# A change to a kernel

A Trainium2 kernel in raw Bass. Each change is traced through the code before it is run; then its result is given, and at the end why.

## The inputs

From the reference program:

~~~python
kernel_name = 'mk_lm_tower_d2_tok_ids768_r4_0ce7c9'
~~~

The reference program's inputs, by name, type and shape:

~~~text
x: int32 [4, 1024]
L0_tok_weight: float32 [192, 50257]
L0_attn_W_qkv: float32 [12, 16, 48]
L0_attn_b_qkv: float32 [12, 48]
L0_attn_W_out: float32 [192, 192]
L0_attn_b_out: float32 [192]
L0_ffn_router_w: float32 [192, 8]
L0_ffn_router_b: float32 [8]
L0_ffn_w1: float32 [8, 192, 512]
L0_ffn_w2: float32 [8, 192, 512]
L0_ffn_w3: float32 [8, 512, 192]
L1_attn_w_qkv: float32 [576, 192]
L1_attn_b_qkv: float32 [576]
L1_attn_w_proj: float32 [192, 192]
L1_attn_b_proj: float32 [192]
L1_attn_projection: float32 [64, 16]
L1_ffn_w_router: float32 [8, 192]
L1_ffn_expert_bias: float32 [8]
L1_ffn_Wg: float32 [8, 384, 192]
L1_ffn_Wu: float32 [8, 384, 192]
L1_ffn_Wd: float32 [8, 192, 384]
L1_ffn_sg: float32 [384, 192]
L1_ffn_su: float32 [384, 192]
L1_ffn_sd: float32 [192, 384]
~~~

## The kernel

This version passes the check below. Parts that the changes do not touch are left out, as marked.

~~~python
from contextlib import ExitStack, contextmanager
import numpy as np
import concourse.bass as bass
from concourse import mybir
F32 = mybir.dt.float32
BF16 = mybir.dt.bfloat16
I32 = mybir.dt.int32
U32 = mybir.dt.uint32
ALU = mybir.AluOpType
ACT = mybir.ActivationFunctionType
AX = mybir.AxisListType
P = 128
D = 192
DB = D - P
B, S = 4, 1024
T = B * S
NT = T // P
CT = 4
CHUNK = CT * P
TB = S // P
H, HD = 12, 16
GH = 4
NG = H // GH
GD = GH * HD
E = 8
EPS = 1e-5
SCALE0 = float(D) ** -0.5
PARTS = 3
Q_STACK = (0, 0, 1, 1, 0, 2)
K_STACK = (0, 1, 0, 1, 2, 0)
SK = len(Q_STACK) * HD
# ... lines 32 to 39 stand in the diff
    taken = []
    def new_sem(name, start=START):
        taken.append(nc.alloc_semaphore(name))
        if start:
            nc.sync.sem_inc(taken[-1], start)
        return taken[-1]
    yield new_sem
    nc.clear_and_free_semaphores(taken)
    nc.all_engine_barrier()
class Chain:
    def __init__(self, eng, sem, per_turn=0, turn=0):
        self.eng, self.sem, self.base, self.n, self.per_turn = eng, sem, turn * per_turn, 0, per_turn
    def __call__(self, ins):
        self.n += 1
        ins.then_inc(self.sem, 1)
        self.eng.wait_ge(self.sem, START + self.base + self.n)
def sems(new_sem, names):
    return {n: new_sem(n) for n in names.split()}
def layer_norm_stats(nc, dve, link, tiles, stats, mv, var_eps, var_ready):
    dve.nop(nofuse=True)
    for j, tile in enumerate(tiles):
        last = nc.vector.bn_stats(stats[:, j, :], tile)
    link(last)
    dve.nop(nofuse=True)
    for j in range(len(tiles)):
        last = nc.vector.bn_aggr(mv[:, j, :], stats[:, j, :])
    link(last)
    nc.vector.tensor_scalar(var_eps, mv[:, :, 1], EPS, None, ALU.add).then_inc(var_ready, 1)
# ... lines 68 to 74 left out
        last = nc.vector.tensor_scalar(normed[:, j, :], tile, mv[:, j, 0:1], tmp[:, j:j + 1],
                                       ALU.subtract, ALU.mult)
    return last
def pipeline(eng, turns, start, step, finish):
    start()
    step((0, 0), None, (1, 0))
    with eng.Fori(0, turns - 1) as i:
        step((1, i), (0, i), (0, i + 1))
        step((0, i + 1), (1, i), (1, i + 1))
    step((1, turns - 1), (0, turns - 1), None)
    finish()
def load_stacks(eng, s, b, g):
    for which, (stack, order) in enumerate(((s.q_stack, Q_STACK), (s.k_stack, K_STACK))):
        for k, part in enumerate(order):
            src = s.qk_parts[which, part, bass.ds(b * D + g * GD, GD), :]
            eng.dma_start(stack[k * HD:(k + 1) * HD, g, :, :],
                          src.rearrange("(s r) t -> r s t", r=HD)).then_inc(s.loaded[g], 16)
def embed_and_project(nc, a, s):
    with ExitStack() as ctx:
        new_sem = ctx.enter_context(semaphores(nc))
        def sb(name, shape, dt=F32):
            return ctx.enter_context(nc.sbuf_tensor("ep_" + name, shape, dt))
        h, v_nat, ps = s.h, s.v_nat, s.psum
        ids = sb("ids", [P, NT], I32)
        w_a = sb("w_a", [P, 2, P])
        w_b = sb("w_b", [DB, P])
        wv_a = sb("wv_a", [P, D])
        wv_b = sb("wv_b", [DB + 1, D])
        bias = sb("bias", [P, 3])
# ... lines 104 to 115 left out
        two = {n: [new_sem(f"ep_{n}{u}") for u in range(2)] for n in
               ("var", "std", "xn", "xt_ps", "xt", "v_ps", "high", "middle", "low", "sent")}
# ... lines 118 to 122 left out
        def _(pool):
# ... lines 124 to 129 left out
            for chunk in range(-GATHERED_AHEAD, NT // CT):
                for t in range((chunk + GATHERED_AHEAD) * CT, min((chunk + GATHERED_AHEAD + 1) * CT, NT)):
                    if t >= TB:
                        pool.wait_ge(gathered[t % TB], 16 * (t // TB))
                    pool.indirect_dma_start(out=h[:, t, :], out_offset=None, in_=a["table"],
                                            in_offset=bass.IndirectOffsetOnAxis(ap=ids[:, t:t + 1], axis=0)
# ... lines 136 to 160 left out
        def _(dve):
            nc.vector.memset(xt_b[DB:DB + 1, :, :], 1.0).then_inc(m["ep_ones"], 1)
            def tiles_of(u, k):
                return [h[:, k * TB + (u * CT + j), :] for j in range(CT)]
            def chain(u, k):
# ... lines 166 to 186 left out
            def step(this, prev, nxt):
# ... lines 188 to 203 left out
        def _(act):
# ... lines 205 to 217 left out
            def step(this, prev, nxt):
                u, k = this
                for r in range(3):
# ... lines 221 to 224 left out
                    nc.scalar.activation(parts[:, u, r, 0, :], ps[:, PS_QK + r, :], ACT.Identity,
                                         bias=bias[:, r:r + 1]).then_inc(two["high"][u], 1)
# ... lines 227 to 230 left out
            def finish():
                for u in range(2):
                    act.wait_ge(two["sent"][u], START + 64)
                load_stacks(act, s, 0, 0)
            pipeline(act, B, start, step, finish)
        @block.tensor
        def _(pe):
# ... lines 238 to 240 left out
            def transpose(u, k, prev):
                pe.wait_ge(two["xn"][u], START + k + 1)
                if prev:
                    pe.wait_ge(two["xt"][prev[0]], START + 2 * (prev[1] + 1))
# ... lines 245 to 248 left out
            def step(this, prev, nxt):
                u, k = this
                pe.wait_ge(two["xt"][u], START + 2 * (k + 1))
                for r in range(3):
                    if prev:
                        pe.wait_ge(two["high"][prev[0]], START + 3 * prev[1] + r + 1)
# ... lines 255 to 270 left out
def softmax_attention(nc, s):
    with ExitStack() as ctx:
        new_sem = ctx.enter_context(semaphores(nc))
        def sb(name, shape, dt=F32):
            return ctx.enter_context(nc.sbuf_tensor("sa_" + name, shape, dt))
        ps, v_nat, attn = s.psum, s.v_nat, s.attn
# ... lines 277 to 282 left out
        qst, kst, loaded = s.q_stack, s.k_stack, s.loaded
# ... lines 284 to 290 left out
        max_dram = nc.dram_tensor("max_rows_dram", [NG, GH * TB, P], BF16, kind="Internal").ap()
        def per_group(name):
            return [new_sem(f"sa_{name}{g}") for g in range(NG)]
        max_stored, max_loaded, v_ready = map(per_group, ("max_stored", "max_loaded", "v_ready"))
        scores_done, exp_done, pv_done, max_done = map(per_group, ("scores_done", "exp_done", "pv_done", "max_done"))
# ... lines 296 to 303 stand in the diff
        nc.all_engine_barrier()
        block = ctx.enter_context(nc.Block())
        def max_units(g, first, last):
            return [("max", g, k // (2 * TB), k // 2 % TB, k % 2) for k in range(first, last)]
        UNITS = GH * TB * 2
        AHEAD = 5
        PER = UNITS // STEPS
        before = max_units(0, 0, UNITS) + [("rows", 0, 0), ("rows", 0, 1)] + max_units(1, 0, AHEAD * PER)
# ... lines 312 to 334 left out
        place = {last: {u: n for n, u in enumerate(order(last))} for last in (False, True)}
# ... lines 336 to 347 left out
        def _(sp):
            for g in range(1, NG):
                load_stacks(sp, s, 0, g)
# ... lines 351 to 360 stand in the diff
                        n1, b1 = ((g + 1) % NG, b + (g + 1) // NG)
                        for half in range(2):
                            r, k = uses(b, place[last][("rows", n1, half)])
                            sp.wait_ge(ring_free[r], START + k + 1)
                            sp.nop(nofuse=True)
                        load_max(sp, n1, b1)
                    if not last:
# ... lines 368 to 374 stand in the diff
            pool.wait_ge(v_init, START + 1)
            nc.gpsimd.memset(v_ext[:, :, :, :, HD:HD + 1], 1.0).then_inc(v_init, 1)
            pool.wait_ge(v_init, START + 2)
            nc.gpsimd.memset(kst[SK:SK + 1, :, :, :], 1.0).then_inc(ones_row, 1)
            pool.wait_ge(ones_row, START + 1)
            with pool.Fori(0, B) as b:
# ... lines 381 to 386 left out
        def _(dve):
            def consume(b, n, unit, r, k):
# ... lines 389 to 395 left out
                elif kind == "rows":
                    nc.vector.tensor_scalar(max_rows[:, g, unit[2], :], slot[0:HD, 0:P], -1.0, None,
                                            ALU.mult).then_inc(ring_free[r], 1)
                else:
# ... lines 400 to 403 left out
                    dst = attn[:, bass.ds(b * TB + half * IT, IT), g * GD:(g + 1) * GD]
                    nc.vector.tensor_tensor(dst.rearrange("p i (s d) -> p i s d", s=GH), heads[:, :, :, 0:HD],
                                            inv[:, half].unsqueeze(3).to_broadcast([P, IT, GH, HD]),
                                            ALU.mult).then_inc(ring_free[r], 1)
            def combine(g, turn, n):
                for i in range(n - SLOTS + 1, n + 1):
                    r, k = turn(i)
# ... lines 411 to 417 stand in the diff
                consume(0, n, unit, n % SLOTS, n // SLOTS)
            def sequence(b, last):
                units = order(last)
                newest = {unit[1]: max(i for i, u in enumerate(units[:n]) if u[:2] == ("max", unit[1]))
                          for n, unit in enumerate(units) if unit[0] == "rows"}
                combine_at = {g: min(last_max + SLOTS, place[last][("rows", g, 0)]) for g, last_max in newest.items()}
# ... lines 424 to 433 left out
        def _(act):
            def exps(b, g, st):
# ... lines 436 to 446 left out
            def copy_out(b, g, half, last):
                act.wait_ge(pv_done[g], START + STEPS * b + TB * (half + 1))
# ... lines 449 to 466 left out
        def _(pe):
# ... lines 468 to 507 left out
            for n, unit in enumerate(before):
                if unit[0] == "max" and unit[2:] == (0, 0, 0):
                    pe.wait_ge(loaded[unit[1]], START + 16 * LOADS)
# ... lines 511 to 517 left out
            def sequence(b, last):
                n = 0
                for g in range(NG):
                    for st in range(STEPS):
# ... lines 522 to 525 left out
                        for what in ORDER:
# ... lines 527 to 532 left out
                            elif left:
                                unit = left.pop(0)
                                ug = unit[1]
                                if unit[2:] == (0, 0, 0):
                                    pe.wait_ge(loaded[ug], START + 16 * LOADS * ((b if ug > g else b + 1) + 1))
# ... lines 538 to 545 left out
def close_attention(nc, a, s, layer):
    with ExitStack() as ctx:
        new_sem = ctx.enter_context(semaphores(nc))
        def sb(name, shape, dt=F32):
            return ctx.enter_context(nc.sbuf_tensor(f"ca{layer}_" + name, shape, dt))
        h, attn, ps = s.h, s.attn, s.psum
        router = a[f"w{layer}_router"]
        RB = router.shape[0] - P
        wo_a = sb("wo_a", [P, D])
        wo_b = sb("wo_b", [DB + 1, D])
        wr_a = sb("wr_a", [P, E])
        wr_b = sb("wr_b", [RB, E])
        rows = sb("rows", [P, 2, CT, D])
        rows_ta = sb("rows_ta", [P, 2, CHUNK])
        rows_tb = sb("rows_tb", [DB + 1, 2, CHUNK])
        x2 = sb("x2", [P, 2, CT, D])
        x2_ta = sb("x2_ta", [P, 2, CHUNK])
        x2_tb = sb("x2_tb", [DB + 1, 2, CHUNK])
        stats = sb("stats", [P, 2, CT, 6])
        mv = sb("mv", [P, 2, CT, 2])
        var_eps = sb("var_eps", [P, 2, CT])
        std = sb("std", [P, 2, CT])
        tmp = sb("tmp", [P, 2, CT])
        weights, ones, chain = (new_sem(f"ca{layer}_{n}") for n in ("weights", "ones", "chain"))
        two = {n: [new_sem(f"ca{layer}_{n}{u}") for u in range(2)] for n in
               ("rows", "rows_ps", "rows_act", "out_ps", "var", "std", "x2", "x2_ps", "x2_act", "x2_dve",
                "logits_ps", "logits", "kept", "added")}
# ... lines 573 to 578 stand in the diff
                             (wr_a[:], router[0:P, :]), (wr_b[:], router[P:, :])):
# ... lines 580 to 590 stand in the diff
                pool.wait_ge(two["rows_ps"][u], START + k)
                pool.nop(nofuse=True)
                nc.gpsimd.tensor_copy(rows[:, u], attn[:, tiles_of((u, k)), :]).then_inc(two["rows"][u], 1)
                pool.wait_ge(two["rows"][u], START + k + 1)
            def keep(u, k):
                pool.wait_ge(two["x2"][u], START + k + 1)
                pool.nop(nofuse=True)
                nc.gpsimd.tensor_copy(attn[:, tiles_of((u, k)), :], x2[:, u]).then_inc(two["kept"][u], 1)
# ... lines 599 to 607 stand in the diff
            nc.vector.memset(x2_tb[DB:DB + 1, :, :], 1.0).then_inc(ones, 1)
            def copy_x2(u, k):
                dve.wait_ge(two["x2_ps"][u], START + k + 1)
                dve.wait_ge(two["logits_ps"][u], START + k)
# ... lines 612 to 617 left out
            def step(this, prev, nxt):
                u, k = this
                link = Chain(dve, chain, 7, 2 * k + u)
                for half in range(2):
                    dve.wait_ge(two["out_ps"][u], START + 2 * k + half + 1)
                    tiles = h[:, tiles_of(this, 2 * half, 2), :]
                    nc.vector.tensor_tensor(tiles, tiles, ps[:, PS_O + half, 0:2 * D].rearrange(
                        "p (t d) -> p t d", d=D), ALU.add).then_inc(two["added"][u], 1)
                if prev:
                    copy_x2(*prev)
                dve.wait_ge(two["added"][u], START + 2 * k + 2)
                tiles = [h[:, k * TB + (u * CT + j), :] for j in range(CT)]
# ... lines 630 to 636 stand in the diff
                    copy_logits(*prev)
            def finish():
                copy_x2(1, B - 1)
                copy_logits(1, B - 1)
            pipeline(dve, B, lambda: None, step, finish)
        @block.scalar
        def _(act):
# ... lines 644 to 652 left out
            def step(this, prev, nxt):
# ... lines 654 to 660 left out
            def start():
                act.wait_ge(ones, START + 2)
# ... lines 663 to 665 left out
        def _(pe):
            pe.wait_ge(weights, START + 64)
            pe.wait_ge(ones, START + 2)
# ... lines 669 to 678 left out
            def transpose_x2(u, k):
                pe.wait_ge(two["x2"][u], START + k + 1)
                pe.wait_ge(*before(two["x2_act"], u, k))
                pe.wait_ge(*before(two["x2_dve"], u, k))
                transposes(x2[:, u], PS_XA, PS_XB).then_inc(two["x2_ps"][u], 1)
# ... lines 684 to 703 left out
            def step(this, prev, nxt):
# ... lines 705 to 711 left out
            def finish():
                transpose_x2(1, B - 1)
                compute_logits(1, B - 1)
            pipeline(pe, B, lambda: transpose_rows(0, 0), step, finish)
def blocks_of(k):
    n = k * NT + E - 1
    return n + n % 2
def route(nc, a, s, layer, k_top):
    with ExitStack() as ctx:
        new_sem = ctx.enter_context(semaphores(nc))
# ... lines 722 to 727 stand in the diff
        all_ones = sb("all_ones", [P, P])
        expert_i = sb("expert_i", [P, E], I32)
        block_i = sb("block_i", [P, NBLK], I32)
        expert_f = sb("expert_f", [P, E])
        block_f = sb("block_f", [P, NBLK])
        bias = sb("bias", [P, E])
        top = sb("top", [P, NT])
        shifted = sb("shifted", [P, NT, E])
        exps = sb("exps", [P, NT, E])
# ... lines 737 to 745 stand in the diff
        count_i = sb("count_i", [P, E], I32)
        n_blocks = sb("n_blocks", [P, E])
        end_block = sb("end_block", [P, E])
        start_row = sb("start_row", [P, E])
# ... lines 750 to 760 stand in the diff
        def _(sp):
            if layer == 1:
                sp.dma_start(bias[:], a["b1_expert"]).then_inc(m["bias"], 16)
        @block.gpsimd
# ... lines 765 to 770 stand in the diff
                                    pattern=[[1, P]], channel_multiplier=-1).then_inc(m["ones"], 1)
        @block.tensor
        def _(pe):
            pe.wait_ge(m["ones"], START + 2)
            pe.wait_ge(m["chosen"], START + k_top)
# ... lines 776 to 781 stand in the diff
            nc.scalar.activation(exps[:], shifted[:], ACT.Exp).then_inc(m["exps"], 1)
        @block.vector
        def _(dve):
            link = Chain(dve, m["chain"])
            def over(x, shape):
                return x.to_broadcast(shape)
            te = [P, NT, E]
            link(nc.vector.tensor_reduce(top[:], s.logits[:], AX.X, ALU.max))
            nc.vector.tensor_tensor(shifted[:], s.logits[:], over(top[:].unsqueeze(2), te),
                                    ALU.subtract).then_inc(m["shifted"], 1)
            dve.wait_ge(m["exps"], START + 1)
            link(nc.vector.tensor_reduce(total[:], exps[:], AX.X, ALU.add))
            link(nc.vector.reciprocal(total[:], total[:]))
            link(nc.vector.tensor_tensor(scores[:], exps[:], over(total[:].unsqueeze(2), te), ALU.mult))
            ranked = scores
            if layer == 1:
# ... lines 798 to 821 stand in the diff
                link(nc.vector.tensor_scalar(weight_sum[:], weight_sum[:], 1e-9, None, ALU.add))
                link(nc.vector.reciprocal(weight_sum[:], weight_sum[:]))
                for k in range(k_top):
                    link(nc.vector.tensor_tensor(s.gate[:, k, :], s.gate[:, k, :], weight_sum[:], ALU.mult))
            dve.wait_ge(m["ranks"], START + 1)
            link(nc.vector.tensor_copy(tile_sum[:].rearrange("p t e -> p (t e)"), ps[:, 1, 0:KT * E]))
            dve.wait_ge(m["ones"], START + 2)
# ... lines 829 to 838 left out
            link(nc.vector.tensor_scalar(start_row[:], start_row[:], float(P), None, ALU.mult))
            kte = [P, KT, E]
            link(nc.vector.tensor_tensor(place[:], run_sum[:].rearrange("p e t -> p t e"), tile_sum[:], ALU.subtract))
            link(nc.vector.tensor_tensor(place[:], place[:], ps[:, 0, 0:KT * E].rearrange("p (t e) -> p t e", e=E),
                                         ALU.add))
            link(nc.vector.tensor_tensor(place[:], place[:], over(start_row[:].unsqueeze(1), kte), ALU.add))
# ... lines 845 to 850 stand in the diff
                link(nc.vector.memset(owner[:], float(E)))
            link(nc.vector.tensor_tensor(reached[:], over(block_f[:].unsqueeze(2), nbe),
# ... lines 853 to 860 stand in the diff
            return ctx.enter_context(nc.sbuf_tensor(f"ex{layer}_" + name, shape, dt))
        F = (F0, F1)[layer]
        FC = F // P
        NE = E + layer
        BEFORE = LEAD * layer
        KT = k_top * NT
# ... lines 867 to 873 stand in the diff
        xt = sb("xt", [P, 2, 2, P])
        w_b = sb("w_b", [P, 2, F])
        silu = sb("silu", [P, 2, F])
# ... lines 877 to 887 stand in the diff
            rows = sb("rows", [P, BUFS, k_top, PAIR, D])
            landed = [[new_sem(f"ex_landed{p}_{i}", start=0) for i in range(k_top * PAIR)] for p in range(BUFS)]
            weighted, out_stored = (new_sem("ex_" + n) for n in ("weighted", "out_stored"))
            summed = [new_sem(f"ex_summed{p}") for p in range(BUFS)]
        nc.all_engine_barrier()
        block = ctx.enter_context(nc.Block())
        PS_X, PS_GATE, PS_UP, PS_G, PS_Y = 0, 1, 3, 5, 7
        def routed(k):
            return not isinstance(k, int) or FIRST <= k < LAST
        def shared_tile(k):
# ... lines 898 to 920 stand in the diff
                    for p in range(BUFS):
                        if c:
                            pool.wait_ge(summed[p], START + k_top * c)
                        for k in range(k_top):
                            for j in range(PAIR):
                                i = k * NT + (BUFS * c + p) * PAIR + j
                                pool.indirect_dma_start(out=rows[:, p, k, j, :], out_offset=None, in_=y_rows,
                                                        in_offset=bass.IndirectOffsetOnAxis(ap=s.place[:, i:i + 1],
                                                                                            axis=0)
# ... lines 930 to 950 stand in the diff
                for i in range(0, NT // PAIR, 2):
                    for p in (i % BUFS, (i + 1) % BUFS):
                        sp.wait_ge(summed[p], START + k_top * (i // BUFS + 1))
                    first, n = i * PAIR, 2 * PAIR
                    sp.dma_start(out[first * P:(first + n) * P, :].rearrange("(t p) d -> p t d", p=P),
                                 s.h[:, first:first + n, :]).then_inc(out_stored, 16)
                sp.wait_ge(out_stored, START + 16 * NT // (2 * PAIR))
        @block.scalar
        def _(act):
            def copy_x(k):
                act.wait_ge(x_ps, START + k + 1)
                act.wait_ge(up_ps, START + 2 * k)
                nc.scalar.copy(xt[:].rearrange("p u v c -> p (u v c)"), ps[:, PS_X, :]).then_inc(xt_done, 1)
            def activate(k, u):
                act.wait_ge(gate_ps, START + 2 * k + u + 1)
                act.wait_ge(g_done, START + 2 * k)
                nc.scalar.activation(silu[:, u, :], ps[:, PS_GATE + u, 0:F], ACT.Silu).then_inc(silu_done, 1)
            def step(k):
# ... lines 969 to 978 left out
        def _(dve):
            def product(k, u):
                dve.wait_ge(silu_done, START + 2 * k + u + 1)
                dve.wait_ge(up_ps, START + 2 * k + u + 1)
                dve.wait_ge(g_ps, START + 2 * k)
                nc.vector.tensor_tensor(g[:, u, :], silu[:, u, :], ps[:, PS_UP + u, 0:F], ALU.mult
                                        ).then_inc(g_done, 1)
            def copy_g(k, u):
                dve.wait_ge(g_ps, START + 2 * k + u + 1)
                dve.wait_ge(y_ps, START + k)
                nc.vector.tensor_copy(g_t[:, u, :], ps[:, PS_G + u, 0:F]).then_inc(g_t_done, 1)
            def take_y(k):
                dve.wait_ge(y_ps, START + k + 1)
                if routed(k):
                    dve.wait_ge(stored, START + 16 * (k - FIRST))
                    nc.vector.tensor_copy(y[:].rearrange("p u d -> p (u d)"), ps[:, PS_Y, 0:2 * D]
                                          ).then_inc(y_done, 1)
                else:
                    tiles = s.h[:, shared_tile(k):shared_tile(k) + 2, :]
                    nc.vector.tensor_tensor(tiles, tiles, ps[:, PS_Y, 0:2 * D].rearrange("p (u d) -> p u d", d=D),
                                            ALU.add).then_inc(y_done, 1)
            def step(k):
# ... lines 1001 to 1004 left out
            def mix(n):
# ... lines 1006 to 1009 left out
                for k in range(k_top):
                    weight = s.gate[:, k, pair].unsqueeze(2).to_broadcast([P, PAIR, D])
                    nc.vector.tensor_tensor(rows[:, p, k], rows[:, p, k], weight, ALU.mult).then_inc(weighted, 1)
                for k in range(k_top):
                    dve.wait_ge(weighted, START + k_top * n + k + 1)
                    dve.wait_ge(summed[p], START + k_top * c + k)
# ... lines 1016 to 1037 left out
        def _(pe):
            pe.wait_ge(s.experts_loaded, START + 16 * s.n_expert_loads)
# ... lines 1040 to 1043 left out
            class Weights:
                def __init__(self, k):
                    self.e = [pe.snap(r, min_val=0, max_val=E - 1) for r in next_owner] if routed(k) else None
                def up(self, u, which):
                    if self.e:
                        return up_a[:, which, bass.ds(self.e[u], 1), :].rearrange("p o f -> p (o f)")
                    return up_a[:, which, NE - 1, :]
                def down(self, u, c):
                    if self.e:
                        return down[:, bass.ds(self.e[u], 1), c, :].rearrange("p o d -> p (o d)")
# ... lines 1054 to 1060 stand in the diff
                    for v in range(2):
                        part = 2 * u + v
                        last = nc.tensor.transpose(ps[:, PS_X, part * P:(part + 1) * P], src[:, v * DB:v * DB + P],
                                                   s.ident[:])
                last.then_inc(x_ps, 1)
            def half_rows(k):
                pe.wait_ge(xt_done, START + k + 1)
                pe.wait_ge(g_done, START + 2 * k)
                if routed(k):
                    pe.wait_ge(w_b_done, START + 2 * (k + 1 - FIRST))
# ... lines 1071 to 1074 left out
                last.then_inc(half_done, 1)
# ... lines 1076 to 1080 left out
            def transpose_g(k):
                for u in range(2):
                    pe.wait_ge(g_done, START + 2 * k + u + 1)
# ... lines 1084 to 1086 left out
                    last.then_inc(g_ps, 1)
            def down_project(k, w):
                pe.wait_ge(y_done, START + k)
                for u in range(2):
                    pe.wait_ge(g_t_done, START + 2 * k + u + 1)
# ... lines 1092 to 1094 left out
                last.then_inc(y_ps, 1)
            def step(k, following):
# ... lines 1097 to 1121 left out
def relu_attention(nc, a, s, y_rows):
    with ExitStack() as ctx:
        new_sem = ctx.enter_context(semaphores(nc))
        def sb(name, shape, dt=F32):
            return ctx.enter_context(nc.sbuf_tensor("ra_" + name, shape, dt))
        h, attn, ps = s.h, s.attn, s.psum
# ... lines 1128 to 1130 left out
        HEADS = 2
        PAIRS = H // HEADS
        PA = 4
        R = 32
        NORM = float(HD) ** -0.25
# ... lines 1136 to 1144 left out
        bias = sb("bias", [P, 3])
# ... lines 1146 to 1154 left out
        xt = sb("xt", [P, 2, 2, CHUNK])
# ... lines 1156 to 1188 left out
        place = {unit: n for n, unit in enumerate(order)}
# ... lines 1190 to 1207 left out
        def _(pool):
            def gather(c):
# ... lines 1210 to 1214 left out
                for j in range(CT):
                    t = c * CT + j
                    pool.indirect_dma_start(out=rows[:, u, j, :], out_offset=None, in_=y_rows,
                                            in_offset=bass.IndirectOffsetOnAxis(ap=s.place[:, t:t + 1], axis=0)
                                            ).then_inc(landed[u][j], 16)
            def close_experts(c):
# ... lines 1221 to 1223 left out
                chunk = slice(c * CT, (c + 1) * CT)
# ... lines 1225 to 1241 left out
        def _(dve):
# ... lines 1243 to 1245 left out
            def close_experts(c):
                for sem in landed[c % 2]:
                    dve.wait_ge(sem, 16)
                chunk = slice(c * CT, (c + 1) * CT)
# ... lines 1250 to 1253 left out
            def prepare(c):
                u = c % 2
                tiles = [h[:, c * CT + j, :] for j in range(CT)]
# ... lines 1257 to 1321 left out
        def _(act):
# ... lines 1323 to 1329 left out
            def copy_qk(c):
                for r in range(3):
                    unit = ("qk", c, r)
                    act.wait_ge(*full(unit))
                    nc.scalar.activation(qk[:, c % 2, r, :], ps[:, bank(unit), :], ACT.Identity,
                                         bias=half_bias[:, r:r + 1], scale=NORM).then_inc(ring_free[bank(unit)], 1)
# ... lines 1336 to 1366 left out
        def _(pe):
# ... lines 1368 to 1437 left out
            def accumulate(c):
# ... lines 1439 to 1447 left out
                for j in range(CT):
                    first, final = u == 0 and j == 0, u == 1 and j == CT - 1
# ... lines 1450 to 1510 left out
def expert_weights(nc, a, layer):
    up_a, up_b, down = (a[f"e{layer}_{n}"] for n in ("up_a", "up_b", "down"))
    with ExitStack() as ctx:
        new_sem = ctx.enter_context(semaphores(nc))
        def sb(name, shape):
            return ctx.enter_context(nc.sbuf_tensor(f"w_e{layer}_{name}", shape, F32))
        tiles = sb("up_a", up_a.shape), sb("up_b", [P] + list(up_b.shape[2:])), sb("down", down.shape)
# ... lines 1518 to 1524 stand in the diff
            return ctx.enter_context(nc.sbuf_tensor(name, shape, dt))
        def scratch(name, shape, dt=F32):
            return nc.dram_tensor(name, shape, dt, kind="Internal").ap()
        s = Stores()
        s.psum = ctx.enter_context(nc.psum_tensor("psum", [P, 8, 512], F32))
        s.h = sb("h", [P, NT, D])
        s.attn = sb("attn", [P, NT, D])
        s.ident = sb("ident", [P, P])
# ... lines 1533 to 1541 stand in the diff
              nc.sbuf_tensor("k_stack", [SK + 1, NG, GH, S], BF16) as s.k_stack):
            s.loaded = [new_sem(f"stacks_loaded{g}") for g in range(NG)]
            embed_and_project(nc, a, s)
            softmax_attention(nc, s)
# ... lines 1546 to 1556 stand in the diff
             L1_ffn_Wd, L1_ffn_sg, L1_ffn_su, L1_ffn_sd):
    f = np.float32
    def rows_of(w, n):
        full = np.zeros((n * P, w.shape[-1]), f)
# ... lines 1561 to 1617 left out
~~~

## The check

Each version is built for the chip and then run in the instruction-level simulator with its race detector on. The run must end, and the outputs must be finite and agree with the reference within bounds. A version can fail by a data race, a semaphore race, a deadlock, NaN or inf, wrong values, a read of memory that it has not written, or a refusal by the build. The simulator fills memory that was never written with NaN and refuses most reads of bytes that still belong to an earlier tile.

## Change 1, to the kernel above

~~~diff
--- before.py
+++ after.py
@@ -32,8 +32,8 @@
 M_FEAT = 64
 KERNEL_EPS = 0.001
 F0, F1 = 512, 384
-LEAD = NT // 2
-MIXED_IN_TAIL = (1, 1, 2, 2, 2, 2, 1)
+LEAD = 6
+MIXED_IN_TAIL = (0, 1, 1, 2, 1, 2, 1, 2, 1, 2, 1, 1)
 START = 1
 @contextmanager
 def semaphores(nc):
@@ -296,8 +296,6 @@
         ring_full = [new_sem(f"sa_ring_full{r}") for r in range(SLOTS)]
         ring_free = [new_sem(f"sa_ring_free{r}") for r in range(SLOTS)]
         out_copied = [new_sem(f"sa_out_copied{r}") for r in range(2)]
-        zeros = sb("zeros", [P, D])
-        zeroed, zeros_stored = (new_sem("sa_" + n) for n in ("zeroed", "zeros_stored"))
         inv_done, v_init, ones_row = (new_sem("sa_" + n)
                                       for n in ("inv_done", "v_init", "ones_row"))
         LOADS = 2 * len(Q_STACK)
@@ -351,10 +349,6 @@
             for n in (UNITS, UNITS + 1):
                 sp.wait_ge(ring_free[n % SLOTS], START + n // SLOTS + 1)
             load_max(sp, 0, 0)
-            sp.wait_ge(zeroed, START + 1)
-            for x_rows, n in zip(s.x_rows, (blocks_of(1), blocks_of(2))):
-                sp.dma_start(x_rows[0:n * P, :].rearrange("(n p) d -> p n d", p=P),
-                             zeros[:].unsqueeze(1).to_broadcast([P, n, D])).then_inc(zeros_stored, 16)
             def sequence(b, last):
                 for g in range(NG):
                     if not (last and g == NG - 1):
@@ -368,7 +362,6 @@
                         sp.wait_ge(scores_done[g], START + 2 * STEPS * (b + 1))
                         load_stacks(sp, s, b + 1, g)
             turns(sp, sequence)
-            sp.wait_ge(zeros_stored, START + 32)
         @block.gpsimd
         def _(pool):
             nc.gpsimd.memset(v_ext[:], 0.0).then_inc(v_init, 1)
@@ -411,7 +404,6 @@
                     dve.wait_ge(ring_free[r], START + k + 1)
                 nc.vector.tensor_tensor(row_max[:, g], half_max[:, g, :, :, 0], half_max[:, g, :, :, 1],
                                         ALU.max).then_inc(max_done[g], 1)
-            nc.vector.memset(zeros[:], 0.0).then_inc(zeroed, 1)
             for n, unit in enumerate(before):
                 if unit[0] == "rows" and unit[2] == 0:
                     combine(unit[1], lambda i: (i % SLOTS, i // SLOTS), n - 1)
@@ -573,6 +565,9 @@
         nc.all_engine_barrier()
         block = ctx.enter_context(nc.Block())
         PS_A, PS_B, PS_O, PS_XA, PS_XB, PS_L = 0, 1, 2, 4, 5, 6
+        def tiles_of(chunk, first=0, n=CT):
+            u, k = chunk
+            return bass.ds(k * TB + (u * CT + first), n)
         @block.sync
         def _(sp):
             for dst, src in ((wo_a[:], a[f"w{layer}_out"][0:P, :]), (wo_b[:], a[f"w{layer}_out"][P:D + 1, :]),
@@ -580,11 +575,13 @@
                 sp.dma_start(dst, src).then_inc(weights, 16)
             for dst, src in s.expert_weights:
                 sp.dma_start(dst, src).then_inc(s.experts_loaded, 16)
+            tokens = s.x_tokens[layer].rearrange("(t p) d -> p t d", p=P)
+            with sp.Fori(0, B) as k:
+                for u in range(2):
+                    sp.wait_ge(two["x2"][u], START + k + 1)
+                    sp.dma_start(tokens[:, tiles_of((u, k)), :], x2[:, u]).then_inc(s.x_saved[u], 16)
         def before(sem, u, k):
             return (sem[1], START + k) if u == 0 else (sem[0], START + k + 1)
-        def tiles_of(chunk, first=0, n=CT):
-            u, k = chunk
-            return bass.ds(k * TB + (u * CT + first), n)
         @block.gpsimd
         def _(pool):
             def take(u, k):
@@ -599,9 +596,12 @@
             def step(this, prev, nxt):
                 if nxt:
                     take(*nxt)
-                if prev:
+                if prev and layer == 1:
                     keep(*prev)
-            pipeline(pool, B, lambda: take(0, 0), step, lambda: keep(1, B - 1))
+            def finish():
+                if layer == 1:
+                    keep(1, B - 1)
+            pipeline(pool, B, lambda: take(0, 0), step, finish)
         @block.vector
         def _(dve):
             nc.vector.memset(rows_tb[DB:DB + 1, :, :], 1.0).then_inc(ones, 1)
@@ -630,7 +630,9 @@
                 layer_norm_stats(nc, dve, link, tiles, stats[:, u], mv[:, u], var_eps[:, u], two["var"][u])
                 dve.wait_ge(two["std"][u], START + k + 1)
                 dve.wait_ge(two["x2_ps"][u], START + k)
-                dve.wait_ge(two["kept"][u], START + k)
+                dve.wait_ge(s.x_saved[u], START + 16 * k)
+                if layer == 1:
+                    dve.wait_ge(two["kept"][u], START + k)
                 layer_norm_apply(nc, link, tiles, x2[:, u], mv[:, u], var_eps[:, u], std[:, u],
                                  tmp[:, u]).then_inc(two["x2"][u], 1)
                 if prev:
@@ -722,6 +724,8 @@
         def sb(name, shape, dt=F32):
             return ctx.enter_context(nc.sbuf_tensor(f"ro{layer}_" + name, shape, dt))
         NBLK, KT = blocks_of(k_top), k_top * NT
+        TABLE_BUFS = 4
+        TAKEN = -1e30
         BEFORE = LEAD * layer
         ps = s.psum
         before_me = sb("before_me", [P, P])
@@ -737,9 +741,18 @@
         total = sb("total", [P, NT])
         scores = sb("scores", [P, NT, E])
         choice = sb("choice", [P, NT, E])
-        best = sb("best", [P, NT, 8])
-        best_i = sb("best_i", [P, NT, 8], U32)
-        best_f = sb("best_f", [P, NT, 8])
+        best = sb("best", [P, NT])
+        tied = sb("tied", [P, NT, E])
+        expert_up = sb("expert_up", [P, E])
+        slot_i = sb("slot_i", [P, P], I32)
+        token_i = sb("token_i", [P, NT], I32)
+        slot_f = sb("slot_f", [P, P])
+        token_f = sb("token_f", [P, NT])
+        place_i = sb("place_i", [P, KT], I32)
+        place_block = sb("place_block", [P, KT])
+        place_slot = sb("place_slot", [P, KT])
+        in_slot = sb("in_slot", [P, TABLE_BUFS, P])
+        in_block = sb("in_block", [P, TABLE_BUFS, NBLK])
         chosen = sb("chosen", [P, k_top, NT, E])
         tile_sum = sb("tile_sum", [P, KT, E])
         run_sum = sb("run_sum", [P, E, KT])
@@ -750,11 +763,11 @@
         place = sb("place", [P, KT, E])
         place_f = sb("place_f", [P, KT])
         reached = sb("reached", [P, NBLK, E])
-        owner = sb("owner", [P, NBLK + 2 * BEFORE])
+        owner = sb("owner", [P, NBLK + BEFORE])
         picked = sb("picked", [P, NT, E])
         weight_sum = sb("weight_sum", [P, NT])
         m = {n: new_sem(f"ro{layer}_{n}") for n in
-             ("chain", "ones", "iota", "shifted", "exps", "chosen", "ranks", "bias")}
+             ("chain", "ones", "iota", "shifted", "exps", "chosen", "ranks", "bias", "table_row", "table")}
         nc.all_engine_barrier()
         block = ctx.enter_context(nc.Block())
         @block.sync
@@ -765,6 +778,8 @@
         def _(pool):
             nc.gpsimd.iota(expert_i[:], [[1, E]], base=0, channel_multiplier=0).then_inc(m["iota"], 1)
             nc.gpsimd.iota(block_i[:], [[1, NBLK]], base=0, channel_multiplier=0).then_inc(m["iota"], 1)
+            nc.gpsimd.iota(slot_i[:], [[1, P]], base=0, channel_multiplier=0).then_inc(m["iota"], 1)
+            nc.gpsimd.iota(token_i[:], [[P, NT]], base=0, channel_multiplier=1).then_inc(m["iota"], 1)
             nc.gpsimd.memset(all_ones[:], 1.0).then_inc(m["ones"], 1)
             pool.wait_ge(m["ones"], START + 1)
             nc.gpsimd.affine_select(out=before_me[:], in_=all_ones[:], compare_op=ALU.is_gt, fill=0.0, base=0,
@@ -776,6 +791,10 @@
             flat = chosen[:].rearrange("p k t e -> p (k t e)")
             nc.tensor.matmul(ps[:, 0, 0:KT * E], before_me[:], flat, start=True, stop=True)
             nc.tensor.matmul(ps[:, 1, 0:KT * E], all_ones[:], flat, start=True, stop=True).then_inc(m["ranks"], 1)
+            for i in range(KT):
+                pe.wait_ge(m["table_row"], START + 2 * (i + 1))
+                nc.tensor.matmul(ps[:, 2, 0:NBLK], in_slot[:, i % TABLE_BUFS, :], in_block[:, i % TABLE_BUFS, :],
+                                 start=(i == 0), stop=(i == KT - 1)).then_inc(m["table"], 1)
         @block.scalar
         def _(act):
             act.wait_ge(m["shifted"], START + 1)
@@ -798,24 +817,31 @@
                 dve.wait_ge(m["bias"], START + 16)
                 link(nc.vector.tensor_tensor(choice[:], scores[:], over(bias[:].unsqueeze(1), te), ALU.add))
                 ranked = choice
-            for t in range(NT):
-                last = nc.vector.max(best[:, t, :], ranked[:, t, :])
-            link(last)
-            for t in range(NT):
-                last = nc.vector.max_index(best_i[:, t, :], best[:, t, :], ranked[:, t, :])
-            link(last)
-            link(nc.vector.tensor_copy(best_f[:], best_i[:]))
-            dve.wait_ge(m["iota"], START + 2)
+            dve.wait_ge(m["iota"], START + 4)
             link(nc.vector.tensor_copy(expert_f[:], expert_i[:]))
+            link(nc.vector.tensor_scalar(expert_up[:], expert_f[:], float(E), None, ALU.subtract))
+            for k in range(k_top):
+                if layer == 0:
+                    best_k = total
+                else:
+                    best_k = best
+                    link(nc.vector.tensor_reduce(best[:], ranked[:], AX.X, ALU.max))
+                link(nc.vector.tensor_tensor(tied[:], ranked[:], over(best_k[:].unsqueeze(2), te), ALU.is_equal))
+                link(nc.vector.tensor_tensor(tied[:], tied[:], over(expert_up[:].unsqueeze(1), te), ALU.mult))
+                link(nc.vector.tensor_reduce(best[:], tied[:], AX.X, ALU.min))
+                nc.vector.tensor_tensor(chosen[:, k], over(expert_up[:].unsqueeze(1), te),
+                                        over(best[:].unsqueeze(2), te), ALU.is_equal).then_inc(m["chosen"], 1)
+                dve.wait_ge(m["chosen"], START + k + 1)
+                if k + 1 < k_top:
+                    link(nc.vector.tensor_scalar(tied[:], chosen[:, k], TAKEN, None, ALU.mult))
+                    link(nc.vector.tensor_tensor(choice[:], choice[:], tied[:], ALU.add))
             link(nc.vector.tensor_copy(block_f[:], block_i[:]))
-            for k in range(k_top):
-                nc.vector.tensor_tensor(chosen[:, k], over(expert_f[:].unsqueeze(1), te),
-                                        over(best_f[:, :, k:k + 1], te), ALU.is_equal).then_inc(m["chosen"], 1)
+            link(nc.vector.tensor_copy(slot_f[:], slot_i[:]))
+            link(nc.vector.tensor_copy(token_f[:], token_i[:]))
             if layer == 0:
                 link(nc.vector.tensor_copy(s.gate[:, 0, :], total[:]))
             else:
                 for k in range(k_top):
-                    dve.wait_ge(m["chosen"], START + k + 1)
                     link(nc.vector.tensor_tensor(picked[:], scores[:], chosen[:, k], ALU.mult))
                     link(nc.vector.tensor_reduce(s.gate[:, k, :], picked[:], AX.X, ALU.add))
                 link(nc.vector.tensor_tensor(weight_sum[:], s.gate[:, 0, :], s.gate[:, 1, :], ALU.add))
@@ -845,6 +871,19 @@
             link(nc.vector.tensor_tensor(place[:], place[:], chosen[:].rearrange("p k t e -> p (k t) e"), ALU.mult))
             link(nc.vector.tensor_reduce(place_f[:], place[:], AX.X, ALU.add))
             link(nc.vector.tensor_copy(s.place[:, 0:KT], place_f[:]))
+            link(nc.vector.tensor_copy(place_i[:], place_f[:]))
+            link(nc.vector.tensor_scalar(place_i[:], place_i[:], P.bit_length() - 1, None, ALU.arith_shift_right))
+            link(nc.vector.tensor_copy(place_block[:], place_i[:]))
+            link(nc.vector.tensor_scalar(place_slot[:], place_block[:], float(P), None, ALU.mult))
+            link(nc.vector.tensor_tensor(place_slot[:], place_f[:], place_slot[:], ALU.subtract))
+            for i in range(KT):
+                buf, t = i % TABLE_BUFS, i % NT
+                if i >= TABLE_BUFS:
+                    dve.wait_ge(m["table"], START + i - TABLE_BUFS + 1)
+                nc.vector.tensor_scalar(in_slot[:, buf, :], slot_f[:], place_slot[:, i:i + 1], None, ALU.is_equal
+                                        ).then_inc(m["table_row"], 1)
+                nc.vector.tensor_scalar(in_block[:, buf, :], block_f[:], place_block[:, i:i + 1], token_f[:, t:t + 1],
+                                        ALU.is_equal, ALU.mult).then_inc(m["table_row"], 1)
             nbe = [P, NBLK, E]
             routed = owner[:, BEFORE:BEFORE + NBLK]
             if BEFORE:
@@ -853,8 +892,10 @@
                                          over(end_block[:].unsqueeze(1), nbe), ALU.is_ge))
             link(nc.vector.tensor_reduce(routed, reached[:], AX.X, ALU.add))
             link(nc.vector.tensor_scalar(routed, routed, float(E - 1), None, ALU.min))
-            link(nc.vector.tensor_copy(s.owner[:, 0:NBLK + 2 * BEFORE], owner[:]))
-def experts(nc, a, s, layer, k_top, x_rows, y_rows, out):
+            link(nc.vector.tensor_copy(s.owner[:, 0:NBLK + BEFORE], owner[:]))
+            dve.wait_ge(m["table"], START + KT)
+            nc.vector.tensor_copy(s.slot_tokens[:, 0:NBLK], ps[:, 2, 0:NBLK])
+def experts(nc, a, s, layer, k_top, x_tokens, y_rows, out):
     with ExitStack() as ctx:
         new_sem = ctx.enter_context(semaphores(nc))
         def sb(name, shape, dt=F32):
@@ -867,7 +908,7 @@
         ROUTED = blocks_of(k_top) // 2
         FIRST = BEFORE // 2
         LAST = FIRST + ROUTED
-        PAIRS = LAST + FIRST
+        PAIRS = LAST + (NT // 2 - FIRST) * layer
         ps = s.psum
         up_a, up_b, down = s.up_a, s.up_b, s.down
         x = sb("x", [P, 2, D])
@@ -877,11 +918,10 @@
         g = sb("g", [P, 2, F])
         g_t = sb("g_t", [P, 2, F])
         y = sb("y", [P, 2, D])
-        (loaded, x_ps, xt_done, half_done, gate_ps, silu_done, up_ps, g_done, g_ps, g_t_done, y_ps, y_done, stored,
-         w_b_done, rows_placed) = (new_sem(f"ex{layer}_{n}") for n in (
-             "loaded", "x_ps", "xt", "half", "gate_ps", "silu", "up_ps", "g", "g_ps", "g_t", "y_ps", "y", "stored",
-             "w_b", "rows_placed"))
-        scattered = [new_sem(f"ex{layer}_scattered{i}", start=0) for i in range(8)]
+        (x_ps, xt_done, half_done, gate_ps, silu_done, up_ps, g_done, g_ps, g_t_done, y_ps, y_done, stored,
+         w_b_done) = (new_sem(f"ex{layer}_{n}") for n in (
+             "x_ps", "xt", "half", "gate_ps", "silu", "up_ps", "g", "g_ps", "g_t", "y_ps", "y", "stored", "w_b"))
+        x_landed = [new_sem(f"ex{layer}_x_landed{u}") for u in range(2)]
         if layer == 1:
             PAIR, BUFS = 2, 4
             ROUNDS = NT // (BUFS * PAIR)
@@ -898,23 +938,29 @@
             return 2 * k if k < FIRST else LEAD + 2 * (k - LAST)
         @block.gpsimd
         def _(pool):
-            for i in range(KT):
-                pool.indirect_dma_start(out=x_rows, out_offset=bass.IndirectOffsetOnAxis(ap=s.place[:, i:i + 1], axis=0),
-                                        in_=s.attn[:, i % NT, :], in_offset=None).then_inc(scattered[i % 8], 16)
             def own_weights(k):
-                pool.wait_ge(half_done, START + k)
                 for u in range(2):
                     e = pool.value_load(s.owner[0:1, bass.ds(2 * k + u, 1)], min_val=0, max_val=E - 1)
                     nc.gpsimd.tensor_copy(w_b[:, u, :], up_b[:, bass.ds(e, 1), :].rearrange("p o f -> p (o f)")
                                           ).then_inc(w_b_done, 1)
+            def gather_x(n):
+                if n:
+                    pool.wait_ge(x_ps, START + FIRST + n)
+                for u in range(2):
+                    slots = s.slot_tokens[:, 2 * n + u:2 * n + u + 1]
+                    pool.indirect_dma_start(out=x[:, u, :], out_offset=None, in_=x_tokens,
+                                            in_offset=bass.IndirectOffsetOnAxis(ap=slots, axis=0)
+                                            ).then_inc(x_landed[u], 16)
+            for u in range(2):
+                pool.wait_ge(s.x_saved[u], START + 16 * B)
+            gather_x(0)
             pool.wait_ge(s.experts_loaded, START + 16 * s.n_expert_loads)
-            if layer == 0:
-                own_weights(0)
-            for i in range(8):
-                pool.wait_ge(scattered[i], 16 * (KT // 8))
-            pool.nop(nofuse=True).then_inc(rows_placed, 1)
-            with pool.Fori(max(FIRST, 1), LAST) as k:
-                own_weights(k)
+            for n in range(ROUTED):
+                if FIRST + n:
+                    pool.wait_ge(half_done, START + FIRST + n)
+                own_weights(FIRST + n)
+                if n + 1 < ROUTED:
+                    gather_x(n + 1)
             if layer == 1:
                 pool.wait_ge(stored, START + 16 * ROUTED)
                 for c in range(ROUNDS):
@@ -930,21 +976,11 @@
                                                         ).then_inc(landed[p][k * PAIR + j], 16)
         @block.sync
         def _(sp):
-            def load(n):
-                if n:
-                    sp.wait_ge(x_ps, START + FIRST + n)
-                sp.dma_start(x[:], x_rows[2 * n * P:(2 * n + 2) * P, :].rearrange("(u p) d -> p u d", p=P)
-                             ).then_inc(loaded, 16)
             def store(n):
                 sp.wait_ge(y_done, START + FIRST + n + 1)
                 sp.dma_start(y_rows[2 * n * P:(2 * n + 2) * P, :].rearrange("(u p) d -> p u d", p=P), y[:]
                              ).then_inc(stored, 16)
-            sp.wait_ge(rows_placed, START + 1)
-            load(0)
-            load(1)
             for n in range(ROUTED):
-                if n + 2 < ROUTED:
-                    load(n + 2)
                 store(n)
             sp.wait_ge(stored, START + 16 * ROUTED)
             if layer == 1:
@@ -1054,7 +1090,8 @@
                     return down[:, NE - 1, c, :]
             def transpose_x(k):
                 if routed(k):
-                    pe.wait_ge(loaded, START + 16 * (k - FIRST + 1))
+                    for u in range(2):
+                        pe.wait_ge(x_landed[u], START + 16 * (k - FIRST + 1))
                 pe.wait_ge(xt_done, START + k)
                 for u in range(2):
                     src = x[:, u, :] if routed(k) else s.attn[:, shared_tile(k) + u, :]
@@ -1518,7 +1555,7 @@
         full, half = tiles[0], tiles[1]
         loads = [(full[:, 0], up_a[:, 0]), (full[0:DB, 1], up_a[DB:P, 1]), (full[DB:P, 1], up_b[:, 1]),
                  (half[DB:P], up_b[:, 0]), (half[0:DB], up_a[0:DB, 1]), (tiles[2][:], down)]
-        yield tiles, loads, new_sem(f"experts{layer}_loaded")
+        yield tiles, loads, new_sem(f"experts{layer}_loaded"), [new_sem(f"x{layer}_saved{u}") for u in range(2)]
 def tower(nc, a, out):
     with ExitStack() as ctx:
         def sb(name, shape, dt=F32):
@@ -1533,9 +1570,10 @@
         s.logits = sb("logits", [P, NT, E])
         s.gate = sb("gate", [P, 2, NT])
         s.place = sb("place", [P, 2 * NT], U32)
-        s.owner = sb("owner", [P, blocks_of(2) + NT], I32)
+        s.owner = sb("owner", [P, blocks_of(2) + LEAD], I32)
+        s.slot_tokens = sb("slot_tokens", [P, blocks_of(2)], U32)
         s.qk_parts = scratch("qk_parts", [2, PARTS, B * D, S], BF16)
-        s.x_rows = [scratch(f"x_rows{i}", [blocks_of(i + 1) * P, D]) for i in range(2)]
+        s.x_tokens = [scratch(f"x_tokens{i}", [T, D]) for i in range(2)]
         y_rows = [scratch(f"y_rows{i}", [blocks_of(i + 1) * P, D]) for i in range(2)]
         with (semaphores(nc) as new_sem, nc.sbuf_tensor("v_nat", [P, NT, D], F32) as s.v_nat,
               nc.sbuf_tensor("q_stack", [SK + 1, NG, GH, S], BF16) as s.q_stack,
@@ -1546,11 +1584,12 @@
         for layer, k_top in enumerate((1, 2)):
             if layer == 1:
                 relu_attention(nc, a, s, y_rows[0])
-            with expert_weights(nc, a, layer) as ((s.up_a, s.up_b, s.down), s.expert_weights, s.experts_loaded):
+            with expert_weights(nc, a, layer) as (
+                    (s.up_a, s.up_b, s.down), s.expert_weights, s.experts_loaded, s.x_saved):
                 s.n_expert_loads = len(s.expert_weights)
                 close_attention(nc, a, s, layer)
                 route(nc, a, s, layer, k_top)
-                experts(nc, a, s, layer, k_top, s.x_rows[layer], y_rows[layer], out)
+                experts(nc, a, s, layer, k_top, s.x_tokens[layer], y_rows[layer], out)
 def _layouts(x, L0_tok_weight, L0_attn_W_qkv, L0_attn_b_qkv, L0_attn_W_out, L0_attn_b_out, L0_ffn_router_w,
              L0_ffn_router_b, L0_ffn_w1, L0_ffn_w2, L0_ffn_w3, L1_attn_w_qkv, L1_attn_b_qkv, L1_attn_w_proj,
              L1_attn_b_proj, L1_attn_projection, L1_ffn_w_router, L1_ffn_expert_bias, L1_ffn_Wg, L1_ffn_Wu,
~~~

### Trace

1. Hunks in order.
- `LEAD` goes from 16 to 6, and `MIXED_IN_TAIL` gets 12 entries.
- Softmax attention loses `zeros`, `zeroed`, `zeros_stored`, the memset, two stores and their waits.
- `close_attention`: `tiles_of` moves up. SP stores `x2[:, u]` to `x_tokens` on `x_saved[u]`. `keep` runs in layer 1 only, and DVE waits on `x_saved`.
- `route`: `max`/`max_index` are replaced by reduce and compare. New iotas, `place_*`, `in_slot`, `in_block` and a PE accumulation into bank 2 build `slot_tokens`. `owner` shrinks.
- `experts`: the scatter and loads go. `gather_x` fills `x` on `x_landed[u]`, and the PE waits on both.
- `expert_weights` yields `x_saved`. `tower` gets `slot_tokens` and `x_tokens`.

2. Constants. NT = 32, `blocks_of(1)` = 40, `blocks_of(2)` = 72. In layer 1 FIRST = 3, ROUTED = 36, LAST = 39 and PAIRS = 39 + 13 = 52. `shared_tile(39)` = 6 and `shared_tile(51)` = 30, so lead tiles 0..5 and tail tiles 6..31 cover everything. In layer 0 FIRST = 0 and PAIRS = 20. `owner` needs 72 + 6 = 78, which is the width of `s.owner`. The PE code that loads `next_owner` is left out.

3. Tail mixing. Cumulative mixes are 0,1,2,4,5,7,8,10,11,13,14,15. Tail pair j adds shared pair 3+j, so pairs 0..3+j are done after it. The sums never pass 4+j and equal it at j = 9, 10, 11. Is a tile mixed and stored before its shared add? If `mix` follows `take_y` in a turn, the counts hold. The DVE `step` and the mixing loop are left out, so this stays unproved, with no violation in print.

4. Selection. In layer 0 `best_k = total`: after the reciprocal, the top score is exp(0) times `total`, and the old gate already took `total` as the top score. `tied` times `expert_up` (-8..-1), reduced by min, gives the lowest tied expert. In layer 1 the first winner receives -1e30 in `choice`, and the second pass reduces again. Each RAW has a `link`, or `dve.wait_ge(m["chosen"], START + k + 1)`. The four iotas match `START + 4`.

5. Token table. `P.bit_length() - 1` = 7, so `place_i` becomes the block, and `place_slot` is the remainder. PE trip 0 waits `table_row` at START+2, trip 63 at START+128. DVE at i = 4 waits `table` START+1 (matmul 0), and at i = 63 START+60 (matmul 59), so no buffer is overwritten early. Can the PE and DVE lock? The DVE waits for `ranks` before this loop and the PE issues it first, so no.

6. Bank 2 takes at most 72 fp32 columns, with `start` only at i = 0. DVE reads of banks 0 and 1 do not touch it, and `m["table"] >= START + KT` precedes the copy out. Each used slot has one nonzero term, at most 4095. Unused slots sum to 0, so they gather token 0, which is written. That replaces the old zero fill.

7. `gather_x`. For n = 1 in layer 1, Pool waits `x_ps` START+4, meaning pairs 0..3 are transposed, including routed pair 0. The PE waits 16*(k-FIRST+1) on each `x_landed[u]`. One gather per semaphore is in flight, since the next follows `x_ps`. Could `own_weights(n)` before `gather_x(n+1)` deadlock? It needs only half_done through FIRST+n-1, and `xt` being single limits transposes to about one pair ahead. No cycle appears. Last trip n = 35 issues no gather.

8. DRAM order: Pool waits `x_saved[u]` START+64, all four stores per u, before the first gather. The token index t*128+p from `[[P, NT]]` with channel multiplier 1 matches `"(t p) d -> p t d"`.

9. `x2` within `close_attention`. SP waits `two["x2"][u]` START+k+1, then stores. DVE before overwriting waits `s.x_saved[u], START + 16 * k`: START+0 at k = 0, START+16 at k = 1, START+48 at k = 3. That protects the stores of k = 0..2. Who waits for the k = 3 stores to finish reading `x2`? The printed SP body ends after the `Fori`. The only START+64 wait is Pool's in `experts`, after the whole of `route`.

10. Does scope exit close it? `x2` is freed when `close_attention` returns. The exit barrier orders engines, but as the Trainium skill's DMA page states, the ordering a kernel author has for a DMA is its completion semaphore. Issuing it from SP proves only issue. The removed `sp.wait_ge(zeros_stored, START + 32)` did this duty for `zeros`.

11. Do the freed bytes get written in `route`? Assume stack reuse from the same base. `close_attention`, per partition: `wo_a`, `wo_b` 1536, `wr_a`, `wr_b` 64, `rows` 6144, `rows_ta`, `rows_tb` 8192. So `x2` spans 15936..22080. `route`, layer 1, in printed order: through `exps` 3872, through `token_f` about 8512, `place_*` 768, `in_slot` 2048, `in_block` 1152, giving 12480. `chosen` ends at 14528, `tile_sum` at 16576, `run_sum` at 18624, over `x2`. In layer 0 the same sum puts `place_f` near 15680 and `reached` (1280 bytes) across 15936. In layer 0 DVE writes `reached` with no chain from `x_saved`.

12. Correction to the strength: the gap in time is long, so values would probably be right. The hazard is one of order, which a race detector judges. Whether the exit of `Block` drains DMA reads is not printed.

13. Other removals: dropping `keep` in layer 0 is safe, because layer 0 has no shared pair reading `s.attn`. The net space growth is a few KiB beside removed buffers.

14. Weighing: routing, table and gather close on printed waits. The open place is the last turn's store of `x2`, whose bytes `route` reuses before any wait reaches START+64. It is expected in layer 0 at `reached` first. The forecast is a data race, with doubt over the exit drain and the exact layout.

Verdict before the run: it fails with a data race (chance of passing: 37 in 100).

### Result

The version failed with a data race.

~~~text
RaceCondition: Single-core race (core 0)
WRITE(ro0_reached) without proper synchronization with prior op READ(ca0_x2) that updates x0_saved0 to 65, but this WRITE only waited on x0_saved0 >= 49 since its last clear or decrement (769 increments before that are not counted). The prior op is SDMA packets on HWDGE queue of SP (qSPDynamicHW) engines 0,1,2,3,4,5,6,7,8,9,10,11,12,13,14,15 (#210 on engine 0).
Prior Instruction I-5433 :  SP DMACopy out=[dt.float32@x_tokens0_set:R[SP_tmp_5431][[192, 128], [24576, 4], [1, 192]], R64[SP_bcreg1_lo:SP_bcreg1_hi]] in=[dt.float32@ca0_x2_set:[[1536, 128], [192, 4], [1, 192]], R64[SP_bcreg1_lo:SP_bcreg1_hi]] queue=qSPDynamicHW mode=Copy oob_is_err=True cce_op=AluOpType.bypass single_packet=False ant_dge_precooked=True  update:S[x0_saved0]+=16
Current Instruction I-6359 : DVE TensorTensor out=[dt.float32@ro0_reached_set:[[320, 128], [1, 320]]] in=[dt.float32@ro0_block_f_set:[[40, 128], [1, 40], [0, 8]], dt.float32@ro0_end_block_set:[[8, 128], [0, 40], [1, 8]]] op=AluOpType.is_ge  update:S[ro0_chain]++1
~~~

## Why change 1 failed

Another version passed the same check. Against the failing version:

~~~diff
--- before.py
+++ after.py
@@ -550,7 +550,7 @@
         rows = sb("rows", [P, 2, CT, D])
         rows_ta = sb("rows_ta", [P, 2, CHUNK])
         rows_tb = sb("rows_tb", [DB + 1, 2, CHUNK])
-        x2 = sb("x2", [P, 2, CT, D])
+        x2 = s.x2
         x2_ta = sb("x2_ta", [P, 2, CHUNK])
         x2_tb = sb("x2_tb", [DB + 1, 2, CHUNK])
         stats = sb("stats", [P, 2, CT, 6])
@@ -921,7 +921,7 @@
         (x_ps, xt_done, half_done, gate_ps, silu_done, up_ps, g_done, g_ps, g_t_done, y_ps, y_done, stored,
          w_b_done) = (new_sem(f"ex{layer}_{n}") for n in (
              "x_ps", "xt", "half", "gate_ps", "silu", "up_ps", "g", "g_ps", "g_t", "y_ps", "y", "stored", "w_b"))
-        x_landed = [new_sem(f"ex{layer}_x_landed{u}") for u in range(2)]
+        x_landed = [new_sem(f"ex{layer}_x_landed{u}", start=0) for u in range(2)]
         if layer == 1:
             PAIR, BUFS = 2, 4
             ROUNDS = NT // (BUFS * PAIR)
@@ -1091,7 +1091,7 @@
             def transpose_x(k):
                 if routed(k):
                     for u in range(2):
-                        pe.wait_ge(x_landed[u], START + 16 * (k - FIRST + 1))
+                        pe.wait_ge(x_landed[u], 16 * (k - FIRST + 1))
                 pe.wait_ge(xt_done, START + k)
                 for u in range(2):
                     src = x[:, u, :] if routed(k) else s.attn[:, shared_tile(k) + u, :]
@@ -1555,7 +1555,8 @@
         full, half = tiles[0], tiles[1]
         loads = [(full[:, 0], up_a[:, 0]), (full[0:DB, 1], up_a[DB:P, 1]), (full[DB:P, 1], up_b[:, 1]),
                  (half[DB:P], up_b[:, 0]), (half[0:DB], up_a[0:DB, 1]), (tiles[2][:], down)]
-        yield tiles, loads, new_sem(f"experts{layer}_loaded"), [new_sem(f"x{layer}_saved{u}") for u in range(2)]
+        x2 = ctx.enter_context(nc.sbuf_tensor(f"x2_{layer}", [P, 2, CT, D], F32))
+        yield tiles, loads, new_sem(f"experts{layer}_loaded"), x2, [new_sem(f"x{layer}_saved{u}") for u in range(2)]
 def tower(nc, a, out):
     with ExitStack() as ctx:
         def sb(name, shape, dt=F32):
@@ -1585,7 +1586,7 @@
             if layer == 1:
                 relu_attention(nc, a, s, y_rows[0])
             with expert_weights(nc, a, layer) as (
-                    (s.up_a, s.up_b, s.down), s.expert_weights, s.experts_loaded, s.x_saved):
+                    (s.up_a, s.up_b, s.down), s.expert_weights, s.experts_loaded, s.x2, s.x_saved):
                 s.n_expert_loads = len(s.expert_weights)
                 close_attention(nc, a, s, layer)
                 route(nc, a, s, layer, k_top)
~~~

The fault is the last turn's store of `x2`. SP issues `sp.dma_start(tokens[:, tiles_of((u, k)), :], x2[:, u]).then_inc(s.x_saved[u], 16)` for k = 0..3, so `x0_saved0` ends at 1 + 64 = 65. DVE waits `s.x_saved[u], START + 16 * k` before rewriting `x2`; at k = 3 that is 49, which covers only the first three stores. Then `close_attention` returns and frees `x2`, and `route` reuses the bytes: in layer 0 `ro0_reached` (15680 to 16960, counted from the base that both scopes share) overlaps `ca0_x2` (from 15936). The DVE `is_ge` (I-6359) has seen 49, not 65, against the read of I-5433. The only wait for `START + 16 * B` is Pool's in `experts`, too late.

The rule is from the Trainium skill's DMA page: a DMA is ordered by its full completion count, not by issue; the message shows that leaving the scope adds no such wait.

`x2 = s.x2`, the `sbuf_tensor` in `expert_weights` and the widened unpacking keep the bytes owned until after `experts`, past Pool's wait for 65. That is a cure. The passing version also starts `x_landed` at 0 and drops `START` from the PE's wait on it, as `landed` and `scattered` do. Those lines touch neither `x2` nor `x_saved`, so they play no part in the reported race; whether `x_landed` would have failed on its own is not shown. On a chip nothing orders the read before the write either, so stored tokens could be corrupted; how often is not run.

The trace in hindsight. The forecast was right. Steps 9 to 11 decided it: START+48 at k = 3, no wait for START+64 before `route`, and the byte sum that puts `reached` of layer 0 across 15936. Recounted, the `x2` range of 15936..22080, the layer 1 sum to 18624 and the layer 0 `place_f` end at 15680 all hold. No step that bears on the fault is false. Step 7 gives the PE's wait on `x_landed[u]` as 16*(k-FIRST+1), where the printed line has `START + 16 * (k - FIRST + 1)`, and it does not ask why this gather semaphore starts at `START` when the others start at 0. The result settles the doubts of steps 12 and 14: the block exit does not count as completion of the DMA, and the layout reuses the same base. Step 3 rested on left-out lines. Step 11 assumed stack reuse, and the likely right values of step 12 were a guess. The layer 1 overlap is not run.

To carry over. When a new DMA store reads a scoped SBUF buffer inside a loop, check that something waits for the last trip's full completion count before the scope ends and its bytes are reused; a wait that guards only the next overwrite leaves the last store open.
